# A change to a kernel

A Trainium2 kernel in raw Bass. Each change is traced through the code before it is run; then its result is given, and at the end why.

## The kernel

This version passes the check below. Parts that the changes do not touch are left out, as marked.

~~~python
from contextlib import ExitStack
import concourse.bass as bass
from concourse import mybir
F32 = mybir.dt.float32
F32R = mybir.dt.float32r
I16 = mybir.dt.int16
U16 = mybir.dt.uint16
ALU = mybir.AluOpType
ACT = mybir.ActivationFunctionType
AX = mybir.AxisListType
RMAX = bass.bass_isa.ReduceOp.max
P = 128
# ... lines 13 to 33 left out
def quantise_weights(dve, w, code, scale, i, k, step, done):
# ... lines 35 to 43 left out
    elif k == 1:
        dve.tensor_scalar(scale[:, 1, :], scale[:, 0, :], 1.0 / 7.0, TINY, ALU.mult, ALU.max).then_inc(step, 1)
    elif k == 2:
        dve.reciprocal(scale[:, 2, :], scale[:, 1, :]).then_inc(step, 1)
    elif k == 3:
        dve.tensor_tensor(cv, flat, per_block(2), ALU.mult).then_inc(step, 1)
    elif k == 4:
        dve.tensor_scalar(code[:], code[:], -8.0, 7.0, ALU.max, ALU.min).then_inc(step, 1)
    else:
        dve.tensor_tensor(flat, cv, per_block(1), ALU.mult).then_inc(done, 1)
def attention(nc, env, layer, heads, inner, wqkv, wo, bq, bk, bv, gbias, gate, ctx_t, x_in):
# ... lines 55 to 74 left out
    with ctx:
        def sb(name, shape, dt=F32):
            return ctx.enter_context(nc.sbuf_tensor(f"a{layer}_{name}", shape, dt))
        def sem(name):
            sems.append(nc.alloc_semaphore(f"a{layer}_{name}"))
            return sems[-1]
# ... lines 81 to 90 left out
        tg = sb("tg", [P, 1])
# ... lines 92 to 109 left out
        def ln_moments(dve, b, par):
            if first:
                if isinstance(b, int):
# ... lines 113 to 129 left out
        def ln_normalise(dve, b):
            dve.wait_ge(ln_rstd, b + 1)
            for t in range(TT):
                last = dve.tensor_scalar(xn[:, t, :], xtile(b, t), mv[:, t, 0:1], rstd[:, t:t + 1],
                                         ALU.subtract, ALU.mult)
# ... lines 135 to 141 left out
        with setup:
# ... lines 143 to 199 left out
            def _(act):
# ... lines 201 to 211 left out
                act.activation(tg[:], gate_raw[:], ACT.Tanh).then_inc(g_done, 1)
# ... lines 213 to 219 left out
            def _(dve):
# ... lines 221 to 239 left out
                dve.tensor_scalar(gb[:], bo_raw[:], tg[:, 0:1], None, ALU.mult)
# ... lines 241 to 317 left out
        if HP == 8:
            SLOT = ("s0 xt w0 kb w1 s1 p0 q0 w2 s2 p1 w3 at0 w4 s3 p2 mx0 mx1 w5 pr0 pr1 st1 s4 p3 mx2 mx3 ln s5 p4 "
# ... lines 320 to 324 left out
        def slots(eng, step):
            def slot(b, par, pre=True, front=True, middle=True, back=True):
                for what in SLOT:
                    if what[0] == "w":
                        if not isinstance(b, int):
# ... lines 330 to 351 left out
        def masked_keys(eng, full, masked, b, par):
            for c in range(C):
                src = full[:, c, bass.ds(b * S, S)].bitcast(F32)
                last = eng.tensor_tensor(masked[:, par, c, :, :], src.unsqueeze(1).to_broadcast([P, HPC, S]),
                                         head_mask[:].unsqueeze(2).to_broadcast([P, HPC, S]), ALU.mult)
# ... lines 357 to 378 left out
        def _(pool):
            pool.memset(mt[:].bitcast(F32), 0.0).then_inc(cleared, 1)
            pool.memset(prob[:], 0.0).then_inc(cleared, 1)
            def step(what, b, par):
                if what == "kb":
                    if not (isinstance(b, int) and b < 2):
                        pool.wait_ge(outs, (b - 1) * HP)
                    masked_keys(pool, k_lo, kb_lo, b, par).then_inc(kb_lo_ready, 1)
                elif what == "ln":
                    ln_inverse(pool, b)
                    add_bias(pool, b)
                elif what == "st1" and first:
                    pool.wait_ge(n_stats, b + 1)
                    pool.tensor_tensor(var2[:], mv2[:, :, 1], eps[:], ALU.add).then_inc(n_eps, 1)
                    pool.wait_ge(n_eps, b + 1)
                    pool.tensor_tensor(env["rstd_all"][:, bass.ds(b * TT, TT)], var2[:], minus_half[:],
                                       ALU.pow).then_inc(n_rstd, 1)
# ... lines 396 to 398 left out
        def _(act):
            act.wait_ge(cleared, 2)
            def step(what, b, par):
                if what == "xt":
                    act.wait_ge(xt_ready, b + 1)
                    act.activation(xt_hi[:], T0[:, :], ACT.Copy).then_inc(xt_rounded, 1)
                elif what[0] == "q":
                    n = int(what[1])
                    act.wait_ge(q_ready, b * NP + n + 1)
                    src = (T0, X0)[n]
                    for c in range(2):
                        bias = bqk[:, 0, 2 * n + c:2 * n + c + 1] if first else 0.0
                        last = act.activation(q_hi[:, par, 2 * n + c, :], src[:, c * T:(c + 1) * T],
                                              ACT.Identity, bias=bias)
                    last.then_inc(q_rounded, 1)
                elif what == "mt":
                    act.wait_ge(mt_ready, b + 1)
                    act.activation(mt[0:heads, par, :], T0[0:heads, 0:T], ACT.Copy).then_inc(mt_copied, 1)
                elif what[0] == "s" and what[1] != "t":
                    n = int(what[1])
                    act.wait_ge(scores, b * HP + n + 1)
                    if not (isinstance(b, int) and b == 0 and n < 2):
                        act.wait_ge(outs, b * HP + n - 1)
                    act.activation(prob[0:S, n % 2, :, :].rearrange("p a b -> p (a b)"),
                                   (S0, S1)[n % 2][0:S, :], ACT.Exp, scale=SCALE).then_inc(probs, 1)
                elif what[:2] == "at":
                    n = int(what[2])
                    act.wait_ge(at_ready, b * NP + n + 1)
                    act.activation(at_hi[:, 2 * n:2 * n + 2, :].rearrange("p a b -> p (a b)"), T1[:, :],
                                   ACT.Copy).then_inc(at_rounded, 1)
            slots(act, step)
        @block.vector
        def _(dve):
            dve.sem_inc(x_updated, 1)
            def step(what, b, par):
                if what == "norm":
# ... lines 435 to 443 left out
                    for t in range(TT):
# ... lines 445 to 447 left out
                        last = dve.tensor_tensor(a[:, 0:near, :], o[:, :, 0:d],
                                                 rden[:, t, 0:near].unsqueeze(2).to_broadcast([P, near, d]),
                                                 ALU.mult)
                        if wide:
                            last = dve.tensor_scalar(a[:, near, :], out_of(t, near)[:, 0:d],
                                                     rden[:, t, near:heads], None, ALU.mult)
# ... lines 454 to 491 left out
                elif what == "pr1":
                    dve.wait_ge(proj_ready, b + 1)
                    dve.wait_ge(biased, b + 1)
                    for t in range(TT):
                        x = xtile(b, t)
                        last = dve.scalar_tensor_tensor(out=x, in0=T1[:, t * D:(t + 1) * D], scalar=tg[:, 0:1],
                                                        in1=x, op0=ALU.mult, op1=ALU.add)
# ... lines 499 to 510 left out
                elif what == "st2" and first:
                    dve.wait_ge(n_rstd, b + 1)
                    dve.tensor_copy(env["mean_all"][:, bass.ds(b * TT, TT)], mv2[:, :, 0])
                    for t in range(TT):
                        last = dve.tensor_scalar(xn2[:, t, :], xtile(b, t), mv2[:, t, 0:1],
                                                 env["rstd_all"][:, bass.ds(b * TT + t, 1)],
                                                 ALU.subtract, ALU.mult)
# ... lines 518 to 524 left out
        def _(pe):
            def step(what, b, par):
# ... lines 527 to 544 left out
                elif what[:2] == "mx":
# ... lines 546 to 550 left out
                    if not (isinstance(b, int) and b == 0 and g < NMX):
# ... lines 552 to 565 left out
                elif what[0] == "s" and what[1] != "t":
# ... lines 567 to 570 left out
                    if not (isinstance(b, int) and b == 0 and n < 2):
# ... lines 572 to 597 left out
                    else:
                        pe.wait_ge(at_split, b * NP + n)
                    for c in range(2):
                        for t in range(TT):
                            cols = slice((2 * n + c) * P, (2 * n + c + 1) * P)
                            last = pe.transpose(T1[:, c * T + t * P:c * T + (t + 1) * P], att[:, t, cols],
                                                ident[:])
                    last.then_inc(at_ready, 1)
                elif what[:2] == "pr":
                    t = int(what[2])
                    if t == 0:
                        pe.wait_ge(at_split, (b + 1) * NP)
                    for c in range(C):
                        last = three_passes(nc, T1[:, t * D:(t + 1) * D],
                                            at_hi[:, c, t * P:(t + 1) * P], at_lo[:, c, t * P:(t + 1) * P],
                                            wo_hi[:, c, :], wo_lo[:, c, :], c == 0, c == C - 1)
                    if t == TT - 1:
                        last.then_inc(proj_ready, 1)
            slots(pe, step)
    free_semaphores(nc, sems)
def quantised_ffn(nc, env, weights, gate, butterfly):
    bf = butterfly
    xres, banks, ident = env["xres"], env["banks"], env["ident"]
    T0, T1, X0, X1, S0, S1, O0, O1 = banks
    FT = HID0 // P
    G = NT * P // GT
    GTT = GT // P
    sems = []
    ctx = ExitStack()
    with ctx:
        def sb(name, shape, dt=F32):
            return ctx.enter_context(nc.sbuf_tensor(f"f0_{name}", shape, dt))
        def sem(name):
            sems.append(nc.alloc_semaphore(f"f0_{name}"))
            return sems[-1]
        scales = sb("scales", [P, 5])
        codes = sb("codes", [P, 5])
# ... lines 635 to 640 stand in the diff
        d_lo = sb("d_lo", [P, FT, D], F32R)
        hid = sb("hid", [P, FT, NT * P])
        HT = HID1 // P
        TOP = HT.bit_length() - 1
        LOW = P.bit_length() - 1
        top_coef = sb("top_coef", [P, 2, TOP, 2, HT])
        low_coef = sb("low_coef", [P, 2, LOW, 2, HT])
        wide = ExitStack()
        w_hi = wide.enter_context(nc.sbuf_tensor("f0_w_hi", [P, 2, DC, HID0], F32R))
        w_lo = wide.enter_context(nc.sbuf_tensor("f0_w_lo", [P, 2, DC, HID0], F32R))
        def scale_steps(dve, k, done, at):
            dve.tensor_scalar(small[:, 2:3], small[:, 0:1], unit[:, k:k + 1], 1.0 / ACT_MAX,
                              ALU.mult, ALU.mult).then_inc(done, 1)
            dve.wait_ge(done, at + 1)
            dve.tensor_scalar(scales[:, k:k + 1], small[:, 2:3], TINY, None, ALU.max).then_inc(done, 1)
            dve.wait_ge(done, at + 2)
            dve.reciprocal(small[:, 3:4], scales[:, k:k + 1]).then_inc(done, 1)
            dve.wait_ge(done, at + 3)
            dve.tensor_tensor(codes[:, k:k + 1], small[:, 3:4], unit[:, k:k + 1], ALU.mult).then_inc(done, 1)
            dve.wait_ge(done, at + 4)
        def top_stage(pool, y, own, pair, net, i, multiplied, added, at):
            n = y.shape[2]
            r = 1 << i if net == 0 else HT >> (i + 1)
            pool.tensor_tensor(own, y, top_coef[:, net, i, 0, :].unsqueeze(2).to_broadcast([P, HT, n]), ALU.mult)
            yv, pv, cv = (x.rearrange("p (k two s) d -> p k two s d", two=2, s=r) for x in (
                y, pair, top_coef[:, net, i, 1, :].unsqueeze(2).to_broadcast([P, HT, n])))
            for half in range(2):
                for k in range(HT // (2 * r)):
                    last = pool.tensor_tensor(pv[:, k, half, :, :], yv[:, k, 1 - half, :, :], cv[:, k, half, :, :],
                                              ALU.mult)
            last.then_inc(multiplied, 1)
            pool.wait_ge(multiplied, at + 1)
            pool.tensor_tensor(y, own, pair, ALU.add).then_inc(added, 1)
            pool.wait_ge(added, at + 1)
        with ExitStack() as setup:
            wval = setup.enter_context(nc.sbuf_tensor("f0_wval", [P, 3 * FT, D], F32))
            w_in, g_in = [sem(f"w_in{n}") for n in range(3)], sem("g_in")
# ... lines 678 to 690 left out
            def _(sp):
# ... lines 692 to 694 left out
                sp.dma_start(tg[:], gate).then_inc(g_in, 16)
            @block.vector
            def _(dve):
                dve.memset(unit[:, SX:SX + 1], 1.0)
# ... lines 699 to 720 left out
            def _(act):
# ... lines 722 to 725 left out
                act.activation(tg[:], tg[:], ACT.Tanh)
        with wide, ExitStack() as ph:
# ... lines 728 to 763 left out
            def _(dve):
                def step(what, n, g, par):
                    if what == "ln":
                        for t in range(GTT):
                            last = dve.tensor_scalar(
                                xn[:, t, :], xres[:, bass.ds(g * GTT + t, 1), :].rearrange("p o d -> p (o d)"),
                                env["mean_all"][:, bass.ds(g * GTT + t, 1)],
                                env["rstd_all"][:, bass.ds(g * GTT + t, 1)], ALU.subtract, ALU.mult)
                        last.then_inc(x_normed, 1)
                        dve.wait_ge(x_normed, g + 1)
                        dve.tensor_scalar(xcode[:], xn[:], codes[:, SX:SX + 1], None, ALU.mult).then_inc(x_coded, 1)
                        dve.wait_ge(x_coded, g + 1)
                        dve.tensor_copy(xn[:], xcode[:]).then_inc(x_float, 1)
                    elif what == "x":
                        for c in range(DC):
                            dve.wait_ge(xt_rounded, g * DC + c + 1)
                            dve.tensor_tensor(xt_lo[:, par, c, :], (T0, T1)[c][:, :],
                                              xt_hi[:, par, c, :].bitcast(F32), ALU.subtract).then_inc(xt_split, 1)
                    else:
                        dve.wait_ge(stored, g * M + n + 1)
                        dve.tensor_reduce(amax[:, n % 2, bass.ds(g, 1), n // 2], mm[n % 6][:, :], AX.X, ALU.max,
                                          apply_absolute_value=True).then_inc(maxed, 1)
                slots(dve, step)
            @block.tensor
            def _(pe):
                def step(what, n, g, par):
                    if what == "x":
                        pe.wait_ge(x_float, g + 1)
                        for c in range(DC):
                            pe.wait_ge(xt_split, g * DC)
                            for t in range(GTT):
                                last = pe.transpose((T0, T1)[c][:, t * P:(t + 1) * P],
                                                    xn[:, t, c * P:(c + 1) * P], ident[:])
                            last.then_inc(xt_ready, 1)
                    elif what == "m":
                        if n == 0:
                            pe.wait_ge(xt_split, (g + 1) * DC)
                        if not (isinstance(g, int) and g == 0 and n < 6):
                            pe.wait_ge(maxed, g * M + n - 5)
                        f = n // 2
                        for c in range(DC):
                            last = three_passes(nc, mm[n % 6][:, :],
                                                w_hi[:, n % 2, c, f * P:(f + 1) * P],
                                                w_lo[:, n % 2, c, f * P:(f + 1) * P],
                                                xt_hi[:, par, c, :], xt_lo[:, par, c, :], c == 0, c == DC - 1)
                        last.then_inc(prods, 1)
                slots(pe, step)
            @block.scalar
            def _(act):
                def step(what, n, g, par):
                    if what == "x":
                        for c in range(DC):
                            act.wait_ge(xt_ready, g * DC + c + 1)
                            act.activation(xt_hi[:, par, c, :], (T0, T1)[c][:, :], ACT.Copy).then_inc(xt_rounded, 1)
                    if what != "m":
                        return
                    act.wait_ge(prods, g * M + n + 1)
                    f = n // 2
                    if n % 2 == 0:
                        act.activation(hid[:, f, bass.ds(g * GT, GT)], mm[n % 6][:, :], ACT.Copy).then_inc(stored, 1)
                    else:
                        if not (isinstance(g, int) and g == 0 and f < NU):
                            act.wait_ge(u_sent[f % NU], g * 32 + (f // NU) * 16)
                        act.activation(ubuf[:, f % NU, :], mm[n % 6][:, :], ACT.Copy).then_inc(stored, 1)
# ... lines 828 to 845 left out
                        pool.wait_ge(z_sent, 16)
                    pool.dma_start(z[:], bf["w_con"][:, cols].rearrange("(t p) d -> p t d", p=P)).then_inc(z_in, 16)
                    pool.wait_ge(z_in, 16 * (half + 1))
                    for i in range(TOP):
                        top_stage(pool, z[:], z_own[:], z_pair[:], 1, i, z_mul, z_add, half * TOP + i)
                    pool.dma_start(bf["w2_dram"][:, :, cols], z[:]).then_inc(z_sent, 16)
                pool.wait_ge(z_sent, 32)
        NCH = 12
        CW = FT * NT * P // NCH
        flat = hid[:].rearrange("p f t -> p (f t)")
        u_flat = env["u_dram"].rearrange("p f t -> p (f t)")
        cmax = amax[:].rearrange("p n g f -> p (n g f)")
        blocks = sb("blocks", [P, 2, HT, P])
        NR = 3
        u_back = [sem(f"u_back{n}") for n in range(NR)]
        first_u = sb("first_u", [P, CW])
        with ExitStack() as ph:
            b_own = ph.enter_context(nc.sbuf_tensor("f0_b_own", [P, 2, HT, P], F32))
            b_cross = ph.enter_context(nc.sbuf_tensor("f0_b_cross", [P, 2, HT, P], F32))
            flip = ph.enter_context(nc.sbuf_tensor("f0_flip", [P, 2, P], F32))
            first_flip = ph.enter_context(nc.sbuf_tensor("f0_first_flip", [P, 2, P], F32))
            flips_in, b_cleared = sem("flips_in"), [sem("b_cleared0"), sem("b_cleared1")]
            flip_in = [sem(f"flip_in{net}") for net in range(2)]
            b_scaled, b_summed, b_ready = ([sem(f"{x}{net}") for net in range(2)] for x in (
                "b_scaled", "b_summed", "b_ready"))
            bank_of = [[X0, X1], [S0, S1]]
            def per_row(net, i, k):
                return low_coef[:, net, bass.ds(i, 1), k, :].rearrange("p o t -> p (o t)").unsqueeze(
                    2).to_broadcast([P, HT, P])
            def first_step(eng, net):
                eng.wait_ge(flips_in, 16)
                eng.tensor_tensor(b_own[:, net], ident[:].unsqueeze(1).to_broadcast([P, HT, P]),
                                  per_row(net, 0, 0), ALU.mult)
                eng.tensor_tensor(b_cross[:, net], first_flip[:, net, :].unsqueeze(1).to_broadcast([P, HT, P]),
                                  per_row(net, 0, 1), ALU.mult).then_inc(b_cleared[net], 1)
                eng.wait_ge(b_cleared[net], 1)
                eng.tensor_tensor(blocks[:, net], b_own[:, net], b_cross[:, net], ALU.add).then_inc(b_ready[net], 1)
# ... lines 883 to 889 stand in the diff
            @block.gpsimd
            def _(pool):
                for n in range(2):
                    pool.wait_ge(t_max, n + 1)
                    pool.partition_all_reduce(small[:, 0:1], small[:, 1:2], P, RMAX).then_inc(t_all, 1)
                first_step(pool, 0)
                with pool.Fori(1, LOW) as i:
                    for net in range(2):
                        pool.wait_ge(b_ready[net], i)
                        pool.tensor_tensor(b_own[:, net], blocks[:, net], per_row(net, i, 0), ALU.mult)
                        pool.tensor_tensor(b_cross[:, net], blocks[:, net], per_row(net, i, 1),
                                           ALU.mult).then_inc(b_scaled[net], 1)
            @block.sync
            def _(sp):
                sp.dma_start(first_u[:], u_flat[:, 0:CW]).then_inc(u_back[0], 16)
                sp.dma_start(first_flip[:], bf["flips"][:, :, 0, :]).then_inc(flips_in, 16)
                for net in range(2):
                    sp.dma_start(flip[:, net, :], bf["flips"][:, net, 1, :]).then_inc(flip_in[net], 16)
                with sp.Fori(2, LOW) as i:
                    for net in range(2):
                        sp.wait_ge(b_summed[net], i - 1)
                        sp.dma_start(flip[:, net, :], bf["flips"][:, net, bass.ds(i, 1), :].rearrange(
                            "p o m -> p (o m)")).then_inc(flip_in[net], 16)
            @block.tensor
            def _(pe):
                with pe.Fori(1, LOW) as i:
                    for net in range(2):
                        pe.wait_ge(b_scaled[net], i)
                        pe.wait_ge(flip_in[net], i * 16)
                        for k in range(2):
                            tiles = slice(k * HT // 2, (k + 1) * HT // 2)
                            pe.matmul(bank_of[net][k][:, :], ident[:],
                                      b_own[:, net, tiles, :].rearrange("p t m -> p (t m)"), start=True, stop=False)
                            last = pe.matmul(bank_of[net][k][:, :],
                                             flip[:, net, :],
                                             b_cross[:, net, tiles, :].rearrange("p t m -> p (t m)"),
                                             start=False, stop=True)
                        last.then_inc(b_summed[net], 1)
            @block.vector
            def _(dve):
                for n, k in enumerate((SG, SU)):
                    dve.tensor_copy(unit[:, k:k + 1], scales[:, SX:SX + 1])
                    dve.tensor_reduce(small[:, 1:2], amax[:, n, :, :].rearrange("p g f -> p (g f)"), AX.X,
# ... lines 933 to 940 stand in the diff
                        i = j * 2 + par
                        part = flat[:, bass.ds(i * CW, CW)]
                        dve.wait_ge(sig_ready, i + 1)
                        dve.tensor_scalar(scode[:], sig[:, par, :], 65536.0, None, ALU.mult).then_inc(scoded, 1)
                        dve.wait_ge(scoded, i + 1)
                        dve.tensor_tensor(part, gcode[:, par, :], scode[:], ALU.mult).then_inc(gated, 1)
                        dve.wait_ge(gated, i + 1)
                        dve.tensor_reduce(cmax[:, bass.ds(i, 1)], part, AX.X, ALU.max,
# ... lines 949 to 955 stand in the diff
                    act.activation(gcode[:, par, :], flat[:, bass.ds(i * CW, CW)], ACT.Identity,
                                   scale=codes[:, SG:SG + 1]).then_inc(gcoded, 1)
                    act.wait_ge(gcoded, i + 1)
                    act.activation(sig[:, par, :], gcode[:, par, :], ACT.Sigmoid,
                                   scale=scales[:, SG:SG + 1]).then_inc(sig_ready, 1)
                def composed(i, net):
                    act.wait_ge(b_summed[net], i)
                    for k in range(2):
                        last = act.activation(
                            blocks[:, net, k * HT // 2:(k + 1) * HT // 2, :].rearrange("p t m -> p (t m)"),
                            bank_of[net][k][:, :], ACT.Copy)
                    last.then_inc(b_ready[net], 1)
                chunk(0, 0, False)
                chunk(1, 1, False)
                with act.Fori(1, NCH // 2) as j:
                    chunk(j * 2, 0, True)
                    composed(j, 0)
                    chunk(j * 2 + 1, 1, True)
                    composed(j, 1)
                composed(LOW - 1, 0)
                composed(LOW - 1, 1)
        with ExitStack() as ph:
            ubuf = [first_u] + [ph.enter_context(nc.sbuf_tensor(f"f0_uback{n}", [P, CW], F32)) for n in range(1, NR)]
            ucode = ph.enter_context(nc.sbuf_tensor("f0_ucode", [P, 2, CW], I16))
            gcode = ph.enter_context(nc.sbuf_tensor("f0_g2code", [P, 2, CW], I16))
            d_max, d_all, d_scale = sem("d_max"), sem("d_all"), sem("d_scale")
            ucoded, g2coded, multiplied, d_maxed = (sem(x) for x in ("ucoded", "g2coded", "multiplied", "d_maxed"))
            y = ph.enter_context(nc.sbuf_tensor("f0_y", [P, HT, D + 1], F32))
            z = ph.enter_context(nc.sbuf_tensor("f0_z2", [P, HT * (D + 1)], F32))
            z_tiles = z[:, 0:HT * D].rearrange("p (t d) -> p t d", d=D)
            y_own = z[:].rearrange("p (t d) -> p t d", d=D + 1)
            HWB = D // 2 + 1
            y_pair = blocks[:].rearrange("p n t m -> p (n t m)")[:, 0:HT * HWB].rearrange("p (t d) -> p t d", d=HWB)
            y_in, z_back, y_prod, z_prod, bias_prod, y_out, z_out, bias_out, z_stored, y_mul, y_add, y_stored = (
                sem(x) for x in ("y_in", "z_back", "y_prod", "z_prod", "bias_prod", "y_out", "z_out", "bias_out",
                                 "z_stored", "y_mul", "y_add", "y_stored"))
            y_banks, z_banks = [X0, X1, S0, S1], [O0, O1, T0, T1]
# ... lines 993 to 1032 left out
            def _(act):
                def chunk(j, k, n):
                    i = j * 6 + n
                    act.wait_ge(u_back[k], (j * 2 + n // NR + 1) * 16)
                    if not (isinstance(j, int) and j == 0 and n < 2):
# ... lines 1038 to 1040 left out
                    act.activation(gcode[:, n % 2, :], flat[:, bass.ds(i * CW, CW)], ACT.Identity,
                                   scale=codes[:, S2:S2 + 1]).then_inc(g2coded, 1)
# ... lines 1043 to 1073 left out
            def _(dve):
                dve.tensor_reduce(small[:, 1:2], cmax[:, 0:NCH], AX.X, ALU.max).then_inc(d_max, 1)
                dve.wait_ge(d_all, 1)
                scale_steps(dve, S2, d_scale, 0)
                dve.tensor_tensor(unit[:, SO:SO + 1], scales[:, S2:S2 + 1], scales[:, SU:SU + 1],
                                  ALU.mult).then_inc(d_scale, 1)
                with dve.Fori(0, NCH // 2) as j:
                    for par in range(2):
# ... lines 1082 to 1084 left out
                        dve.tensor_tensor(part, gcode[:, par, :], ucode[:, par, :], ALU.mult).then_inc(multiplied, 1)
# ... lines 1086 to 1088 left out
        with ExitStack() as ph:
# ... lines 1090 to 1103 left out
            def _(dve):
# ... lines 1105 to 1107 left out
                dve.tensor_tensor(back[:], scales[:, SO:SO + 1], tg[:, 0:1], ALU.mult).then_inc(e_scale, 1)
                dve.wait_ge(e_scale, 5)
                def code(b, par, again):
                    if again:
                        dve.wait_ge(o_split, b - 1)
                    dve.tensor_scalar(ocode[:, par, :, :], hid[:, :, bass.ds(b * T, T)], codes[:, SO:SO + 1], None,
                                      ALU.mult).then_inc(ocoded, 1)
# ... lines 1115 to 1118 left out
                def add(b, par):
                    dve.wait_ge(down, b + 1)
                    for t in range(TT):
                        x = xres[:, bass.ds(b * TT + t, 1), :].rearrange("p o d -> p (o d)")
                        last = dve.scalar_tensor_tensor(out=x, in0=ybank[2 * par + t][:, 0:D], scalar=back[:, 0:1],
                                                        in1=x, op0=ALU.mult, op1=ALU.add)
# ... lines 1125 to 1173 left out
def butterfly_ffn(nc, env, w1_dram, w2_dram, up_bias, out_bias, gate, out):
# ... lines 1175 to 1181 left out
    with ctx:
        def sb(name, shape, dt=F32):
            return ctx.enter_context(nc.sbuf_tensor(f"f1_{name}", shape, dt))
        def sem(name):
            sems.append(nc.alloc_semaphore(f"f1_{name}"))
            return sems[-1]
        w1_hi = sb("w1_hi", [P, DC, HID1], F32R)
        w1_lo = sb("w1_lo", [P, DC, HID1], F32R)
        w2_hi = sb("w2_hi", [P, HT, D], F32R)
        w2_lo = sb("w2_lo", [P, HT, D], F32R)
        b1 = sb("b1", [P, HT])
        gb = sb("gb", [P, D])
        tg = sb("tg", [P, 1])
        minus_half = sb("minus_half", [P, GTT])
        eps = sb("eps", [P, GTT])
        u = sb("u", [P, HT, D + 1])
        v = sb("v", [P, HT, D])
        ub = sb("ub", [P, HT])
        ob = sb("ob", [P, 2, D])
        u_in, v_in, small_in, turned, w1_rounded, w1_ready, v_rounded, w2_ready, g_done, ob_sum, gb_ready = (
            sem(x) for x in ("u_in", "v_in", "small_in", "turned", "w1_rounded", "w1_ready", "v_rounded", "w2_ready",
                             "g_done", "ob_sum", "gb_ready"))
        TURNS = [(c, t0) for c in range(DC) for t0 in range(0, HT, 4)]
        turn_banks = [X0, X1, S0, S1]
        mv = sb("mv", [P, GTT, 2])
        bn = sb("bn", [P, GTT, 6])
        var = sb("var", [P, GTT])
        rstd = sb("rstd", [P, GTT])
        xn = sb("xn", [P, GTT, D])
        xt_hi = sb("xt_hi", [P, 2, DC, GT], F32R)
        xt_lo = sb("xt_lo", [P, 2, DC, GT], F32R)
        h = sb("h", [P, 2, GT])
        h_hi = sb("h_hi", [P, 2, HT, GT], F32R)
        h_lo = sb("h_lo", [P, 2, HT, GT], F32R)
        ln_bn, ln_stats, ln_eps, ln_rstd, ln_xn, biased = (sem(x) for x in (
            "ln_bn", "ln_stats", "ln_eps", "ln_rstd", "ln_xn", "biased"))
        xt_ready, xt_rounded, xt_split = sem("xt_ready"), sem("xt_rounded"), sem("xt_split")
        h_sum, h_ready, h_rounded, h_split = sem("h_sum"), sem("h_ready"), sem("h_rounded"), sem("h_split")
        passed = sem("passed")
        cleared = sem("cleared")
        y_sum, y_added, y_sent = sem("y_sum"), sem("y_added"), sem("y_sent")
        hbank = [X0, X1, S0, S1]
        ybank = [O0, O1]
# ... lines 1225 to 1230 stand in the diff
                            step("weights", 0, 0, 0)
                    if front and m == 6:
                        step("x", 0, g + 2, par)
                    if middle:
                        step("h", m, g + 1, 1 - par)
                for t in range(GTT):
                    if back:
                        step("y", t, g, par)
            slot(-2, 0, middle=False, back=False)
            slot(-1, 1, back=False)
            slot(0, 0)
            slot(1, 1)
            with eng.Fori(1, (G - 2) // 2) as j:
                slot(j * 2, 0)
                slot(j * 2 + 1, 1)
            slot(G - 2, 0, front=False)
            slot(G - 1, 1, front=False, middle=False)
        block = ctx.enter_context(nc.Block())
        @block.vector
        def _(dve):
            def xtile(g, t):
                return xres[:, bass.ds(g * GTT + t, 1), :].rearrange("p o d -> p (o d)")
            def step(what, n, g, par):
                if what == "ln":
                    for t in range(GTT):
                        last = dve.bn_stats(bn[:, t, :], xtile(g, t))
                    last.then_inc(ln_bn, 1)
                    dve.wait_ge(ln_bn, g + 1)
                    dve.sem_inc(passed, 1)
                    for t in range(GTT):
                        last = dve.bn_aggr(mv[:, t, :], bn[:, t, :])
                    last.then_inc(ln_stats, 1)
                    dve.wait_ge(ln_rstd, g + 1)
                    for t in range(GTT):
                        last = dve.tensor_scalar(xn[:, t, :], xtile(g, t), mv[:, t, 0:1], rstd[:, t:t + 1],
                                                 ALU.subtract, ALU.mult)
                    last.then_inc(ln_xn, 1)
                elif what == "weights":
                    for n, (c, t0) in enumerate(TURNS):
                        dve.wait_ge(w1_rounded, n + 1)
                        cols = slice(t0 * P, (t0 + 4) * P)
                        last = dve.tensor_tensor(w1_lo[:, c, cols], turn_banks[n][:, :],
# ... lines 1273 to 1278 stand in the diff
                    dve.tensor_scalar(gb[:], gb[:], tg[:, 0:1], None, ALU.mult).then_inc(gb_ready, 1)
                    dve.wait_ge(v_rounded, 1)
                    dve.tensor_tensor(w2_lo[:], v[:], w2_hi[:].bitcast(F32), ALU.subtract).then_inc(w2_ready, 1)
                elif what == "x":
                    for c in range(DC):
                        dve.wait_ge(xt_rounded, g * DC + c + 1)
                        dve.tensor_tensor(xt_lo[:, par, c, :], (T0, T1)[c][:, :],
                                          xt_hi[:, par, c, :].bitcast(F32), ALU.subtract).then_inc(xt_split, 1)
                elif what == "h":
                    dve.wait_ge(h_ready, g * HT + n + 1)
                    dve.tensor_copy(h_hi[:, par, n, :], h[:, n % 2, :]).then_inc(h_rounded, 1)
                    dve.wait_ge(h_rounded, g * HT + n + 1)
                    dve.tensor_tensor(h_lo[:, par, n, :], h[:, n % 2, :], h_hi[:, par, n, :].bitcast(F32),
                                      ALU.subtract).then_inc(h_split, 1)
                elif what == "y":
                    dve.wait_ge(y_sum, g * GTT + n + 1)
                    dve.wait_ge(biased, g + 1)
                    x = xtile(g, n)
                    dve.scalar_tensor_tensor(out=x, in0=ybank[n % 2][:, 0:D], scalar=tg[:, 0:1], in1=x,
                                             op0=ALU.mult, op1=ALU.add).then_inc(y_added, 1)
            slots(dve, step)
        @block.gpsimd
        def _(pool):
            pool.memset(minus_half[:], -0.5).then_inc(cleared, 1)
            pool.memset(eps[:], LN_EPS).then_inc(cleared, 1)
            pool.wait_ge(cleared, 2)
            with pool.Fori(0, G) as g:
                pool.wait_ge(ln_stats, g + 1)
                pool.tensor_tensor(var[:], mv[:, :, 1], eps[:], ALU.add).then_inc(ln_eps, 1)
                pool.wait_ge(ln_eps, g + 1)
                pool.tensor_tensor(rstd[:], var[:], minus_half[:], ALU.pow).then_inc(ln_rstd, 1)
                pool.wait_ge(gb_ready, 1)
                pool.wait_ge(ln_xn, g + 1)
                for t in range(GTT):
                    x = xres[:, bass.ds(g * GTT + t, 1), :].rearrange("p o d -> p (o d)")
                    last = pool.tensor_tensor(x, x, gb[:], ALU.add)
                last.then_inc(biased, 1)
        @block.scalar
        def _(act):
            def step(what, n, g, par):
                if what == "x":
                    for c in range(DC):
                        act.wait_ge(xt_ready, g * DC + c + 1)
                        act.activation(xt_hi[:, par, c, :], (T0, T1)[c][:, :], ACT.Copy).then_inc(xt_rounded, 1)
                elif what == "weights":
                    for n, (c, t0) in enumerate(TURNS):
# ... lines 1325 to 1330 stand in the diff
                    act.activation(w2_hi[:], v[:], ACT.Copy).then_inc(v_rounded, 1)
                elif what == "h":
                    if isinstance(g, int) and g == 0 and n == 0:
                        act.wait_ge(w1_ready, 1)
                    act.wait_ge(h_sum, g * HT + n + 1)
                    if not (isinstance(g, int) and g == 0 and n < 2):
                        act.wait_ge(h_split, g * HT + n - 1)
                    act.activation(h[:, n % 2, :], hbank[n % 4][:, :], ACT.Gelu,
                                   bias=b1[:, n:n + 1]).then_inc(h_ready, 1)
            slots(act, step)
        @block.tensor
        def _(pe):
            def step(what, n, g, par):
                if what == "weights":
                    pe.wait_ge(u_in, 16)
                    for n, (c, t0) in enumerate(TURNS):
                        for k in range(4):
                            last = pe.transpose(turn_banks[n][:, k * P:(k + 1) * P],
                                                u[:, t0 + k, c * P:(c + 1) * P], ident[:])
                        last.then_inc(turned, 1)
                elif what == "x":
                    pe.wait_ge(ln_xn, g + 1)
                    pe.wait_ge(xt_split, g * DC)
                    for c in range(DC):
                        for t in range(GTT):
                            last = pe.transpose((T0, T1)[c][:, t * P:(t + 1) * P], xn[:, t, c * P:(c + 1) * P],
                                                ident[:])
                        last.then_inc(xt_ready, 1)
                elif what == "h":
                    if isinstance(g, int) and g == 0 and n == 0:
                        pe.wait_ge(w1_ready, 1)
                    if n == 0:
                        pe.wait_ge(xt_split, (g + 1) * DC)
                    if not (isinstance(g, int) and g == 0 and n < 4):
                        pe.wait_ge(h_ready, g * HT + n - 3)
                    for c in range(DC):
                        last = three_passes(nc, hbank[n % 4][:, :], w1_hi[:, c, n * P:(n + 1) * P],
                                            w1_lo[:, c, n * P:(n + 1) * P], xt_hi[:, par, c, :],
                                            xt_lo[:, par, c, :], c == 0, c == DC - 1)
                    last.then_inc(h_sum, 1)
                elif what == "y":
                    if isinstance(g, int) and g == 0 and n == 0:
                        pe.wait_ge(w2_ready, 1)
                    if n == 0:
                        pe.wait_ge(h_split, (g + 1) * HT)
                    if not (isinstance(g, int) and g == 0 and n < 2):
                        pe.wait_ge(y_added, g * GTT + n - 1)
                    for m in range(HT):
                        last = three_passes(nc, ybank[n % 2][:, 0:D], h_hi[:, par, m, n * P:(n + 1) * P],
                                            h_lo[:, par, m, n * P:(n + 1) * P], w2_hi[:, m, :], w2_lo[:, m, :],
                                            m == 0, m == HT - 1)
                    last.then_inc(y_sum, 1)
            slots(pe, step)
        @block.sync
        def _(sp):
# ... lines 1386 to 1388 left out
            sp.dma_start(tg[:], gate).then_inc(small_in, 16)
# ... lines 1390 to 1489 left out
~~~

## The check

Each version is built for the chip and then run in the instruction-level simulator with its race detector on. The run must end, and the outputs must be finite and agree with the reference within bounds. A version can fail by a data race, a semaphore race, a deadlock, NaN or inf, wrong values, a read of memory that it has not written, or a refusal by the build. The simulator fills memory that was never written with NaN and refuses most reads of bytes that still belong to an earlier tile.

## Change 1, to the kernel above

~~~diff
--- before.py
+++ after.py
@@ -635,6 +635,7 @@
         small = sb("small", [P, 4])
         unit = sb("unit", [P, 5])
         tg = sb("tg", [P, 1])
+        warm = sb("warm", [P, 1])
         amax = sb("amax", [P, 2, G, FT])
         SX, SG, SU, S2, SO = range(5)
         d_hi = sb("d_hi", [P, FT, D], F32R)
@@ -883,7 +884,7 @@
             gcode = ph.enter_context(nc.sbuf_tensor("f0_gcode", [P, 2, CW], I16))
             sig = ph.enter_context(nc.sbuf_tensor("f0_sig", [P, 2, CW], F32))
             scode = ph.enter_context(nc.sbuf_tensor("f0_scode", [P, CW], U16))
-            t_max, t_all, t_scale, s_ready = sem("t_max"), sem("t_all"), sem("t_scale"), sem("s_ready")
+            t_max, t_all, t_scale = sem("t_max"), sem("t_all"), sem("t_scale")
             gcoded, sig_ready, scoded, gated, c_maxed = (sem(x) for x in (
                 "gcoded", "sig_ready", "scoded", "gated", "c_maxed"))
             block = ph.enter_context(nc.Block())
@@ -933,8 +934,7 @@
                                       ALU.max).then_inc(t_max, 1)
                     dve.wait_ge(t_all, n + 1)
                     scale_steps(dve, k, t_scale, 4 * n)
-                dve.tensor_scalar(unit[:, S2:S2 + 1], scales[:, SG:SG + 1], 1.0 / 65536, None,
-                                  ALU.mult).then_inc(s_ready, 1)
+                dve.tensor_scalar(unit[:, S2:S2 + 1], scales[:, SG:SG + 1], 1.0 / 65536, None, ALU.mult)
                 first_step(dve, 1)
                 with dve.Fori(0, NCH // 2) as j:
                     for par in range(2):
@@ -949,7 +949,8 @@
                                           apply_absolute_value=True).then_inc(c_maxed, 1)
             @block.scalar
             def _(act):
-                act.wait_ge(s_ready, 1)
+                act.activation(warm[:], tg[:], ACT.Sigmoid)
+                act.wait_ge(t_scale, 4)
                 def chunk(i, par, again):
                     if again:
                         act.wait_ge(gated, i - 1)
@@ -1225,6 +1226,8 @@
         def slots(eng, step):
             def slot(g, par, front=True, middle=True, back=True):
                 for m in range(HT):
+                    if isinstance(g, int) and g == -1 and m == 0:
+                        step("w2", 0, 0, 0)
                     if front and m == 1:
                         step("ln", 0, g + 2, par)
                         if isinstance(g, int) and g == -2:
@@ -1273,6 +1276,7 @@
                                                  w1_hi[:, c, cols].bitcast(F32), ALU.subtract)
                     dve.wait_ge(small_in, 48)
                     dve.tensor_tensor(b1[:], u[:, :, D], ub[:], ALU.add).then_inc(w1_ready, 1)
+                elif what == "w2":
                     dve.tensor_tensor(gb[:], ob[:, 0, :], ob[:, 1, :], ALU.add).then_inc(ob_sum, 1)
                     dve.wait_ge(g_done, 1)
                     dve.wait_ge(ob_sum, 1)
@@ -1325,6 +1329,7 @@
                         act.wait_ge(turned, n + 1)
                         act.activation(w1_hi[:, c, t0 * P:(t0 + 4) * P], turn_banks[n][:, :],
                                        ACT.Copy).then_inc(w1_rounded, 1)
+                elif what == "w2":
                     act.wait_ge(small_in, 48)
                     act.activation(tg[:], tg[:], ACT.Tanh).then_inc(g_done, 1)
                     act.wait_ge(v_in, 16)
~~~

### Trace

**Step 1. The diff in order.**
- Hunk 1: new SBUF buffer `warm` [P,1] F32 in `quantised_ffn`, allocated between `tg` and `amax`.
- Hunk 2: semaphore `s_ready` is no longer allocated.
- Hunk 3: the DVE write of `unit[:, S2:S2+1]` loses its increment.
- Hunk 4: ACT runs a Sigmoid from `tg` into `warm`, then waits `t_scale` >= 4 in place of `s_ready` >= 1.
- Hunk 5: `slots` of `butterfly_ffn` calls `step("w2", ...)` at g == -1, m == 0.
- Hunk 6: on DVE the `gb`, `w2_lo` part of "weights" moves under "w2".
- Hunk 7: on ACT the `small_in` wait, Tanh, `v_in` wait and `w2_hi` copy move under "w2".

**Step 2. `warm`.** It adds 4 bytes of data per partition, whatever padding the allocator applies. Sizes such as NT and HID0 are left out, so no total can be formed. Nothing reads `warm`. Its operand `tg` is [P,1] F32 in SBUF, the same shape as the output, which is legal for ScalarE.

Who wrote `tg`? In the setup block `sp.dma_start(tg[:], gate).then_inc(g_in, 16)` loads it, and `act.activation(tg[:], tg[:], ACT.Tanh)` rewrites it on ACT. Lines 722 to 725, where ACT would wait on `g_in`, are left out and unchanged.

Is the new read behind the Tanh? Both are on ACT, and the phase between them holds a long run of ACT copies whose completions are waited on: `stored` increments reach DVE, `maxed` reaches PE, and `prods` comes back to ACT. The Trainium skill describes the ScalarE queue as strict FIFO but warns that issue order alone does not make a same-engine read-after-write safe on VectorE. Here the distance is a whole phase with completed round trips, not two adjacent instructions. The next writer of `tg` in this function does not appear; DVE only reads it for `back`.

**Step 3. `s_ready` removed.** Its printed uses were the DVE increment and the ACT wait, both gone. The phase's blocks are printed in full (gpsimd, sync, tensor, vector, scalar), and no other line names it.

**Step 4. What ACT needs from the wait.** `chunk` reads `codes[:, SG:SG + 1]`, `scales[:, SG:SG + 1]` and `flat`. DVE loops `for n, k in enumerate((SG, SU))` and calls `scale_steps(dve, k, t_scale, 4 * n)`.
- n = 0, k = SG: `small[:,2]` gives 1, `scales[:, SG]` gives 2, `small[:,3]` gives 3, `codes[:, SG]` gives 4.
- n = 1, k = SU: values 5 to 8, on columns of SU.

So `t_scale` >= 4 is met exactly by the write of `codes[:, SG]`, and `scales[:, SG]` was completed before, since DVE waited for 2 and 3. Could a different increment make 4? Only DVE increments `t_scale`, each after a wait on the previous value, so none can.

**Step 5. What the earlier start newly overlaps.** ACT now runs chunks 0 and 1 while DVE does the SU scaling. DVE then writes `scales[:, SU]`, `codes[:, SU]`, `unit[:, SU]` and `small`: columns disjoint from the SG column ACT reads. DVE reads `amax`; ACT does not touch it.

Can DVE overwrite `flat` under ACT? It writes chunk i after `sig_ready` >= i + 1, which follows ACT's `gcoded` wait on its read of that chunk. ACT overwrites `gcode` and `sig` only from chunk 2 on, under `act.wait_ge(gated, i - 1)`: for i = 2 the value 1, so chunk 0 has been consumed; for i = 11 the value 10, so chunk 9. DVE's `scode` read of `sig` also precedes `gated`.

The `composed(1, 0)` writes to `blocks` sit behind `b_summed`, which comes from `b_scaled`, which comes after pool's reads. For net 1, `b_ready[1]` gets its first increment from DVE's `first_step`; ACT's first needs `b_summed[1]` >= 1, which needs `b_scaled[1]`, which needs `b_ready[1]` >= 1. The two incrementers are ordered without `s_ready`.

**Step 6. The bare `unit[:, S2]` write.** Its input `scales[:, SG]` is complete, since DVE waited to `t_scale` 8. Who reads `unit[:, S2]`? `scale_steps(dve, S2, d_scale, 0)` in the next block, on DVE. The old semaphore was waited on by ACT, never by DVE. Is the write finished by then? After it DVE issues `first_step` and waits on `b_cleared[1]` from its own later instruction, then runs twelve chunks with waits on `scoded` and `gated`. The skill's stale-read warning concerns consecutive DVE ops and says one intervening op removes it; here there are dozens, with completion waits. No other engine's line reads that column in this phase.

**Step 7. Where "w2" runs.** The slot calls carry g = -2, -1, 0, 1, loop registers, G-2, G-1. The test `isinstance(g, int) and g == -1 and m == 0` holds once, in `slot(-1, 1, back=False)`, before "h" with m = 0 and before "ln" for group 1. PE's `step` has no "w2" branch and does nothing, as intended since its old part stays under "weights".

**Step 8. Does the delay make a cycle?** The moved part produces `ob_sum`, `gb_ready`, `w2_ready`, `g_done`, `v_rounded`. Only the "x" steps of group 0 now come before it.
- DVE: "ln" 0, "weights", "x" 0, "w2", "h" (0,0), "ln" 1.
- ACT: "weights", "x" 0, "w2", "h" (0,0).
- PE: "weights", "x" 0, "h" (0,0).
- Pool g = 0: gives `ln_rstd` 1, then waits `gb_ready` 1.

"x" 0 needs `ln_xn` 1, `xt_ready` and `xt_rounded`: none from w2. DVE's "w2" waits on `g_done` and `v_rounded`, which ACT gives without waiting on DVE inside "w2". Does "ln" 1 stall? It needs `ln_rstd` 2, hence pool past `gb_ready`; "w2" precedes it on DVE, so that closes. No printed line waits on `passed`, and its second increment comes after the moved code in both versions.

**Step 9. Data in the moved code.** DVE's `small_in` 48 wait stays in "weights" before `b1`, so `ob` and `ub` keep that wait. ACT keeps its own 48 wait before Tanh. ACT's first use of `b1` is behind `w1_ready`. `tg` for "y" is behind DVE's `g_done` wait; `w2_hi` and `w2_lo` are behind PE's `w2_ready`; `gb` is behind pool's `gb_ready`. PE's "h" reuses X0, X1, S0, S1 after `w1_ready`, which still follows DVE's last turn-bank subtract, itself after ACT's copies.

**Step 10. Weighing.** No printed line gives a fault. The riskiest new access is ACT's read of `codes[:, SG]` during the SU scaling, closed by `act.wait_ge(t_scale, 4)`, with the fourth increment attached to that very write. Next is the unsignalled `unit[:, S2]`, covered by DVE's later completion waits. The forecast is a pass.

Verdict before the run: it passes the check (chance of passing: 93 in 100).

### Result

The version passed the check.

## Why change 1 passed

A near version deadlocked:

~~~text
DeadlockException: Deadlock detected!
simulate(): machine quiescent with 13 timeline(s) still parked — deadlock:
  Core 0: DVE waits for PL, PL waits for DVE.
  The program has branches, so an instruction said to be still to come may never run.
  Core 0: DVE is stuck at I-7518 (TensorScalarPtr, kernel.py:1268): f1_ln_rstd (Sem115) is 1 and must be >= 2. PL I-8080 (TensorTensor, kernel.py:1313) adds 1 on each pass of its loop, and PL is stuck in that loop at I-8082.
[cut]
~~~

From that version to this one:

~~~diff
--- before.py
+++ after.py
@@ -1227,10 +1227,10 @@
             def slot(g, par, front=True, middle=True, back=True):
                 for m in range(HT):
+                    if isinstance(g, int) and g == -1 and m == 0:
+                        step("w2", 0, 0, 0)
                     if front and m == 1:
                         step("ln", 0, g + 2, par)
                         if isinstance(g, int) and g == -2:
                             step("weights", 0, 0, 0)
-                    if isinstance(g, int) and g == -1 and m == 2:
-                        step("w2", 0, 0, 0)
                     if front and m == 6:
                         step("x", 0, g + 2, par)
~~~

The place most likely to break is the position of `step("w2", 0, 0, 0)` inside `slot`. In `slot(-1, 1, back=False)` DVE also runs `step("ln", 0, g + 2, par)` for group 1, at m = 1, and there waits `ln_rstd` >= 2. Pool cannot give that second increment until its first trip passes `pool.wait_ge(gb_ready, 1)`, and `gb_ready` is incremented only in DVE's "w2". The line `if isinstance(g, int) and g == -1 and m == 0:` puts "w2" before that "ln" in DVE's own program order, so pool is released first.

The near version had the call at `m == 2`, after "ln" at m = 1. Its message fits: DVE stuck at I-7518 with `f1_ln_rstd` at 1, needing 2, and PL stuck in its loop at I-8082, past I-8080, the instruction that adds the 1. The part of the message shown does not name PL's wait. By the code it is `gb_ready`: with `f1_ln_rstd` at 1 PL is in its first trip, and DVE has already given the `ln_xn` 1 that this trip also needs. The rule comes from the code: an engine cannot reach a release placed behind a wait that depends on it.

In the starting kernel the same lines stood under "weights", run in `slot(-2, ...)` before "ln" of group 1. The early ACT start is safe because `t_scale` reaches 4 only with the write of `codes[:, SG]`.

The trace in hindsight. The forecast was right. Step 8 decided it: it listed DVE's order as "ln" 0, "weights", "x" 0, "w2", "h" (0,0), "ln" 1, and tied `ln_rstd` 2 to pool passing `gb_ready`. The near version's deadlock confirms that link. Recounted: `t_scale` values 1 to 4 for SG and 5 to 8 for SU, `gated` bounds 1 for chunk 2 and 10 for chunk 11, and twelve chunks all hold. The SBUF room for `warm` and the `g_in` wait before the first Tanh on `tg`, both in step 2, rested on left-out lines. The pass settles both for the build and the simulator's check; a chip was not run.

To carry over. When work that releases another engine is moved later in a software-pipelined slot, list the waits of the same engine that now precede it and check whether any needs that other engine to have passed the release.
